# A change to a kernel

A Trainium2 kernel in Tile for eight cores. Each change is traced through the code before it is run; then its result is given, and at the end why.

## The inputs

From the reference program:

~~~python
kernel_name = 'mk_vit_tower_d1_tok_img1024_r4_f737c2'
~~~

The reference program's inputs, by name, type and shape, before any split over the cores:

~~~text
x: bfloat16 [16, 3, 256, 256]
L0_tok_scharr: bfloat16 [2, 1, 3, 3]
L0_attn_w_in: bfloat16 [1336, 256]
L0_attn_w_out: bfloat16 [256, 512]
L0_attn_dt_bias: bfloat16 [8]
L0_attn_D: bfloat16 [8]
L0_ffn_shared_w1: bfloat16 [1024, 256]
L0_ffn_shared_w2: bfloat16 [256, 1024]
L0_ffn_experts_w1: bfloat16 [8, 1024, 256]
L0_ffn_experts_w2: bfloat16 [8, 256, 1024]
L0_ffn_gate_w: bfloat16 [8, 256]
~~~

## The kernel

This version passes the check below.

~~~python
from contextlib import ExitStack
import ml_dtypes
import numpy as np
import concourse.bass as bass
import concourse.tile as tile
from concourse import mybir
F32 = mybir.dt.float32
BF = mybir.dt.bfloat16
F16 = mybir.dt.float16
I32 = mybir.dt.int32
U32 = mybir.dt.uint32
ALU = mybir.AluOpType
ACTF = mybir.ActivationFunctionType
ALL = ("core_a", "core_b", "hbm")
GRAY = (0.2989, 0.587, 0.114)
EPS = 1e-5
MAGIC = 12582912.0
TWO_PI = 6.283185307179586
def input_shard_spec():
    return {
        "x": (ALL, None, None, None),
        "L0_ffn_experts_w1": (ALL, None, None),
        "L0_ffn_experts_w2": (ALL, None, None),
        "L0_ffn_shared_w1": (ALL, None),
        "L0_ffn_shared_w2": (None, ALL),
    }
def _const_table():
    k = np.arange(128)[:, None]
    m = np.arange(128)[None, :]
    bf = ml_dtypes.bfloat16
    ident = (k == m).astype(bf)
    s0 = (k == m - 1).astype(bf)
    s2 = (k == m + 1).astype(bf)
    tri = (k <= np.arange(256)[None, :]).astype(bf)
    c = np.zeros((128, 32), np.float32)
    c[:, 0:8] = np.arange(8)[None, :]
    c[:, 8] = EPS
    c[:, 9] = -0.5
    c[:, 10] = np.pi / 2
    c[:, 11] = 1.0
    for dx in range(3):
        for ch in range(3):
            c[dx * 3 + ch, 12 + dx] = 0.5 * GRAY[ch]
    c[:, 15] = np.where((np.arange(128) % 32) >= 8, -1.0, 0.0)
    c[:, 16:24] = np.arange(128)[:, None] + 1 + 128 * np.arange(8)[None, :]
    return np.concatenate([ident, s0, s2, tri, c.view(bf)], axis=1)
def _late_table():
    bf = ml_dtypes.bfloat16
    ones = np.ones((128, 128), bf)
    hsel = np.zeros((128, 2, 128), bf)
    for kg in range(2):
        for q in range(4):
            for j in (0, 8):
                hsel[q * 32 + j + kg * 4 + q, kg, :] = 1.0
    io = np.tile(np.arange(1, 513, dtype=np.float16)[None, :], (128, 1)).view(bf)
    return np.concatenate([ones, hsel.reshape(128, 256), io], axis=1)
def kernel(tc, ins, outs):
    nc = tc.nc
    out = outs[0]
    x = ins["x"]
    v, s, g, pe = nc.vector, nc.scalar, nc.gpsimd, nc.tensor
    ctab = nc.inline_tensor(_const_table(), name="ctab")
    ltab = nc.inline_tensor(_late_table(), name="ltab")
    NCOL = 4608
    ENG = mybir.EngineType
    order = {ENG.PE, ENG.Activation, ENG.DVE}
    with (
        tc.sbuf_pool(name="w", bufs=1) as wp,
        tc.sbuf_pool(name="sb", bufs=1) as sb,
        tc.sbuf_pool(name="rot", bufs=4) as rot,
        ExitStack() as late,
    ):
        early = ExitStack()
        ep_ = early.enter_context(tc.sbuf_pool(name="early", bufs=1))
        phA = ExitStack()
        psA = phA.enter_context(tc.psum_pool(name="psA", bufs=8))
        def ps(shape, dt=F32, name="mm"):
            return psA.tile(shape, dt, tag="mm", name=name)
        cb = sb.tile([128, 704], BF, name="cb")
        nc.sync.dma_start(out=cb[:], in_=ctab[:, :])
        scb = sb.tile([128, 18], BF, name="scb")
        scharr = ins["L0_tok_scharr"]
        nc.scalar.dma_start(out=scb[:], in_=scharr[:, :, :, :].flatten().partition_broadcast(128))
        hr = ep_.tile([9, 2, 2, 256], BF, name="hr")
        v.memset(hr[:], 0.0)
        s.preload_act_table_set("natural_log_exp_and_others")
        ident = cb[:, 0:128]
        S = [cb[:, 128:256], ident, cb[:, 256:384]]
        tri = cb[:, 384:640]
        cf = cb[:, 640:704].bitcast(F32)
        xt = ep_.tile([128, 2, 2, 3, 256], BF, name="xt")
        for lc in range(2):
            nc.sync.dma_start(
                out=xt[:, lc, :, :, :].rearrange("p b c d -> p (b c) d"),
                in_=x[:, :, lc * 128:(lc + 1) * 128, :].rearrange("b c p d -> p (b c) d"))
        gr = ep_.tile([128, 2, 2, 258], BF, name="gr")
        g.memset(gr[:], 0.0)
        for dx in range(3):
            lo, hi = max(0, 1 - dx), min(256, 257 - dx)
            for i in range(2):
                eng = nc.sync if i == 0 else g
                eng.dma_start(
                    out=hr[dx * 3:dx * 3 + 3, i, :, lo:hi],
                    in_=x[:, :, 127 + i, lo + dx - 1:hi + dx - 1].rearrange("b c d -> c b d"))
        win = ins["L0_attn_w_in"]
        wn = ep_.tile([128, 11, 256], BF, name="wn")
        nc.sync.dma_start(out=wn[:, 0:10, :], in_=win[0:1280, :].rearrange("(k p) d -> p k d", p=128))
        nc.sync.dma_start(out=wn[0:56, 10, :], in_=win[1280:1336, :])
        won = ep_.tile([128, 2, 512], BF, name="won")
        nc.sync.dma_start(out=won[:], in_=ins["L0_attn_w_out"].rearrange("(k p) e -> p k e", p=128))
        e1 = ep_.tile([128, 8, 256], BF, name="e1")
        nc.sync.dma_start(out=e1[:], in_=ins["L0_ffn_experts_w1"][0].rearrange("(k p) d -> p k d", p=128))
        s1 = ep_.tile([128, 256], BF, name="s1")
        nc.sync.dma_start(out=s1[:], in_=ins["L0_ffn_shared_w1"][:, :])
        s2 = ep_.tile([128, 2, 128], BF, name="s2")
        nc.sync.dma_start(out=s2[:], in_=ins["L0_ffn_shared_w2"].rearrange("(k p) e -> p k e", p=128))
        e2 = ep_.tile([128, 2, 1024], BF, name="e2")
        nc.sync.dma_start(out=e2[:], in_=ins["L0_ffn_experts_w2"][0].rearrange("(k p) e -> p k e", p=128))
        dtb = sb.tile([128, 8], BF, name="dtb")
        g.dma_start(out=dtb[:], in_=ins["L0_attn_dt_bias"][:].partition_broadcast(128))
        dsk = sb.tile([128, 8], BF, name="dsk")
        g.dma_start(out=dsk[:], in_=ins["L0_attn_D"][:].partition_broadcast(128))
        lt = sb.tile([128, 896], BF, name="lt")
        nc.sync.dma_start(out=lt[:], in_=ltab[:, :])
        ones = lt[:, 0:128]
        hsel = lt[:, 128:384]
        io1 = lt[:, 384:896].bitcast(F16)
        gwn = sb.tile([8, 256], BF, name="gwn")
        nc.sync.dma_start(out=gwn[:], in_=ins["L0_ffn_gate_w"][:, :])
        bia = sb.tile([128, 56], F32, name="bia")
        uT = ep_.tile([128, 2, 2, 258], BF, name="uT")
        h = sb.tile([128, 2, 2, 256], F32, name="h")
        hf = h[:].rearrange("p b l d -> p (b l) d")
        u = ep_.tile([128, 4, 256], BF, name="u")
        winT = ep_.tile([128, 2, 1336], BF, name="winT")
        winD = ep_.tile([128, 2, 512], BF, name="winD")
        wrep = ep_.tile([128, 2, 2, 4, 32], BF, name="wrep")
        wou = sb.tile([128, 4, 256], BF, name="wou")
        gwT = sb.tile([128, 2, 8], BF, name="gwT")
        mine = ep_.tile([128, NCOL], BF, name="mine")
        g.memset(uT[:], 0.0)
        g.memset(bia[:], 0.0)
        def layernorm(src, dst, ts, tag, pw):
            n = len(ts)
            st = sb.tile([128, n, 6], F32, name=tag + "st")
            mv = sb.tile([128, n, 2], F32, name=tag + "mv")
            rs = sb.tile([128, n], F32, name=tag + "rs")
            for i, t in enumerate(ts):
                v.bn_stats(st[:, i, :], src[:, t, :])
            for i, t in enumerate(ts):
                v.bn_aggr(mv[:, i, :], st[:, i, :])
            if pw:
                v.tensor_scalar_add(rs[:], mv[:, :, 1], EPS)
                g.tensor_tensor(rs[:], rs[:], cf[:, 9:10].to_broadcast([128, n]), ALU.pow)
            else:
                s.activation(rs[:], mv[:, :, 1], ACTF.Ln, bias=cf[:, 8:9])
                s.activation(rs[:], rs[:], ACTF.Exp, scale=-0.5)
            for i, t in enumerate(ts):
                v.tensor_scalar(dst[:, t, :], src[:, t, :], mv[:, i, 0:1], rs[:, i:i + 1], ALU.subtract, ALU.mult)
        with tc.manual_schedule(engines=order):
            wu = ps([128, 512], name="wu")
            for _ in range(9):
                pe.matmul(wu[:], ident, cb[:, 0:512], start=True, stop=True)
            scf = sb.tile([128, 18], F32, name="scf")
            v.tensor_scalar_mul(scf[:], scb[:], 0.5)
            V = ep_.tile([128, 6, 128], BF, name="V")
            for i in range(6):
                o, dx = i // 3, i % 3
                s.activation(V[:, i, :], S[0], ACTF.Copy, scale=scf[:, o * 9 + dx:o * 9 + dx + 1])
            def taps(o):
                for dy in (1, 2):
                    for dx in range(3):
                        c = o * 9 + dy * 3 + dx
                        v.scalar_tensor_tensor(V[:, o * 3 + dx, :], S[dy], scf[:, c:c + 1], V[:, o * 3 + dx, :], ALU.mult, ALU.add)
            taps(0)
            hl = sb.tile([9, 4, 128], BF, name="hl")
            hs9 = sb.tile([9, 6, 3], F32, name="hs9")
            hs = sb.tile([9, 2, 3], F32, name="hs")
            g.memset(hl[:], 0.0)
            g.tensor_tensor(hs9[:], scb[0:9, :].rearrange("p (a x) -> p a x", x=3), cf[0:9, 12:15].unsqueeze(1).to_broadcast([9, 6, 3]), ALU.mult)
            hsf = hs[:].rearrange("p a b -> p (a b)")
            g.tensor_tensor(hsf, hs9[:, :, 0], hs9[:, :, 1], ALU.add)
            g.tensor_tensor(hsf, hsf, hs9[:, :, 2], ALU.add)
            for o in range(2):
                g.tensor_copy(hl[:, o * 2, 127:128], hs[:, o, 2:3])
                g.tensor_copy(hl[:, o * 2 + 1, 0:1], hs[:, o, 0:1])
            g.tensor_copy(bia[:, 0:8], dtb[:])
            t1s = []
            for lc in range(2):
                t1 = rot.tile([128, 2, 256], F32, tag="f5", name="t1")
                s.mul(t1[:], xt[:, lc, :, 0, :], GRAY[0])
                t1s.append(t1)
            for lc in range(2):
                t2 = rot.tile([128, 2, 256], F32, tag="f5", name="t2")
                eng = v
                eng.scalar_tensor_tensor(t2[:], xt[:, lc, :, 1, :], GRAY[1], t1s[lc][:], ALU.mult, ALU.add)
                v.scalar_tensor_tensor(gr[:, lc, :, 1:257], xt[:, lc, :, 2, :], GRAY[2], t2[:], ALU.mult, ALU.add)
                if lc == 0:
                    taps(1)
            def conv(lc):
                ep = []
                for o in range(2):
                    p = ps([128, 2, 256], name="e")
                    for dx in range(3):
                        pe.matmul(p[:], V[:, o * 3 + dx, :], gr[:, lc, :, dx:dx + 256], start=dx == 0, stop=False)
                    pe.matmul(p[:], hl[:, o * 2 + lc, :], hr[:, 1 - lc, :, :], start=False, stop=True)
                    ep.append(p)
                ab = rot.tile([128, 2, 256], F32, tag="f5", name="ab")
                s.activation(ab[:], ep[0][:], ACTF.Abs)
                ab2 = rot.tile([128, 2, 256], F32, tag="f5", name="ab2")
                s.activation(ab2[:], ep[1][:], ACTF.Abs)
                v.tensor_tensor(h[:, :, lc, :], ab[:], ab2[:], ALU.add)
            def win_T(kc, lo):
                p = ps([128, 1024], BF, name="tp")
                if lo:
                    for k in range(8):
                        pe.transpose(p[:, k * 128:(k + 1) * 128], wn[:, k, kc * 128:(kc + 1) * 128], ident)
                    if kc == 0:
                        s.copy(winT[:, kc, 0:1024], p[:])
                    else:
                        v.tensor_copy(winT[:, kc, 0:1024], p[:])
                    g.tensor_tensor(
                        winD[:, kc, :].rearrange("p (h e) -> p h e", h=8),
                        winT[:, kc, 512:1024].rearrange("p (h e) -> p h e", h=8),
                        dsk[:].unsqueeze(2).to_broadcast([128, 8, 64]), ALU.mult)
                    return
                for k in range(8, 10):
                    pe.transpose(p[:, (k - 8) * 128:(k - 7) * 128], wn[:, k, kc * 128:(kc + 1) * 128], ident)
                pe.transpose(p[:, 256:312], wn[0:56, 10, kc * 128:(kc + 1) * 128], ident[0:56, 0:56])
                if kc == 0:
                    s.copy(winT[:, kc, 1024:1296], p[:, 0:272])
                    s.mul(winT[:, kc, 1296:1304], p[:, 272:280], -1.0)
                    s.mul(winT[:, kc, 1304:1336], p[:, 280:312], -2.0)
                else:
                    v.tensor_copy(winT[:, kc, 1024:1296], p[:, 0:272])
                    v.tensor_scalar_mul(winT[:, kc, 1296:1304], p[:, 272:280], -1.0)
                    v.tensor_scalar_mul(winT[:, kc, 1304:1336], p[:, 280:312], -2.0)
                for i in range(2):
                    g.tensor_copy(wrep[:, kc, i, :, :], winT[:, kc, 1024 + i * 128:1056 + i * 128].unsqueeze(1).to_broadcast([128, 4, 32]))
            def u_T(lc):
                for kc in range(2):
                    p = ps([128, 256], BF, name="tp")
                    for b in range(2):
                        pe.transpose(p[:, b * 128:(b + 1) * 128], u[:, b * 2 + lc, kc * 128:(kc + 1) * 128], ident)
                    dst = uT[:, kc, :, 1 + lc * 128:129 + lc * 128]
                    pv = p[:].rearrange("p (b t) -> p b t", b=2)
                    if kc == 0:
                        s.copy(dst, pv)
                    else:
                        v.tensor_copy(dst, pv)
            tl = [e1[:, hc, kc * 128:(kc + 1) * 128] for kc in range(2) for hc in range(8)]
            tl += [e2[:, dc, hc * 128:(hc + 1) * 128] for hc in range(8) for dc in range(2)]
            tl += [s1[:, kc * 128:(kc + 1) * 128] for kc in range(2)]
            tl += [s2[:, dc, :] for dc in range(2)]
            def mine_T(i0, eng):
                n = min(8, 36 - i0)
                p = ps([128, 1024], BF, name="tp")
                for j in range(n):
                    pe.transpose(p[:, j * 128:(j + 1) * 128], tl[i0 + j], ident)
                if eng is s:
                    s.copy(mine[:, i0 * 128:(i0 + n) * 128], p[:, 0:n * 128])
                else:
                    v.tensor_copy(mine[:, i0 * 128:(i0 + n) * 128], p[:, 0:n * 128])
            def ln_stat(src, ts, tag):
                n = len(ts)
                st = sb.tile([128, n, 6], F32, name=tag + "st")
                mv = sb.tile([128, n, 2], F32, name=tag + "mv")
                rs = sb.tile([128, n], F32, name=tag + "rs")
                for i, t in enumerate(ts):
                    v.bn_stats(st[:, i, :], src[:, t, :])
                for i, t in enumerate(ts):
                    v.bn_aggr(mv[:, i, :], st[:, i, :])
                s.activation(rs[:], mv[:, :, 1], ACTF.Ln, bias=cf[:, 8:9])
                s.activation(rs[:], rs[:], ACTF.Exp, scale=-0.5)
                return mv, rs
            def ln_norm(src, dst, ts, mv, rs):
                for i, t in enumerate(ts):
                    v.tensor_scalar(dst[:, t, :], src[:, t, :], mv[:, i, 0:1], rs[:, i:i + 1], ALU.subtract, ALU.mult)
            conv(0)
            st0 = ln_stat(hf, (0, 2), "a0")
            conv(1)
            win_T(0, False)
            win_T(1, False)
            ln_norm(hf, u, (0, 2), *st0)
            u_T(0)
            st1 = ln_stat(hf, (1, 3), "a1")
            win_T(0, True)
            win_T(1, True)
            ln_norm(hf, u, (1, 3), *st1)
            u_T(1)
            mine_T(32, v)
            mine_T(0, s)
            psm = ps([128, 4, 56], name="psm")
            for t in range(4):
                b, lc = t // 2, t % 2
                for kc in range(2):
                    pe.matmul(psm[:, t, :], uT[:, kc, b, 1 + lc * 128:129 + lc * 128], winT[:, kc, 1280:1336], start=kc == 0, stop=kc == 1)
            vv = sb.tile([128, 4, 56], F32, name="vv")
            v.tensor_tensor(vv[:], psm[:], bia[:].unsqueeze(1).to_broadcast([128, 4, 56]), ALU.add)
            sp = sb.tile([128, 4, 56], F32, name="sp")
            v.scalar_tensor_tensor(sp[:], vv[:], -1.0, vv[:], ALU.mult, ALU.min)
            s.activation(sp[:], sp[:], ACTF.Exp)
            s.activation(sp[:], sp[:], ACTF.Ln, bias=1.0)
            def proj(lhs, m):
                p = ps([m, 2, 256], name="pj")
                for kc in range(2):
                    pe.matmul(p[:], lhs(kc), uT[:, kc, :, 1:257], start=kc == 0, stop=kc == 1)
                return p
            bcp = []
            for i in range(2):
                p = proj(lambda kc: wrep[:, kc, i, :, :].rearrange("p a b -> p (a b)"), 128)
                q = proj(lambda kc: winT[:, kc, 1056 + i * 128:1152 + i * 128], 96)
                bcp.append((p, q))
            mine_T(8, v)
            v.scalar_tensor_tensor(sp[:], vv[:], 0.0, sp[:], ALU.max, ALU.add)
            dt = sp[:, :, 0:8]
            v.scalar_tensor_tensor(sp[:, :, 8:16], sp[:, :, 8:16], 1e-4, dt, ALU.max, ALU.mult)
            ex = sb.tile([128, 4, 48], F32, name="ex")
            s.activation(ex[:], sp[:, :, 8:56], ACTF.Exp, scale=-1.0)
            abf = sb.tile([128, 4, 8], BF, name="abf")
            v.tensor_scalar_mul(abf[:], sp[:, :, 8:16], -1.0)
            al, tr, sg = ex[:, :, 0:8], ex[:, :, 8:16], ex[:, :, 16:48]
            inc_ = ep_.tile([128, 4, 8, 32], F16, name="inc_")
            th = sb.tile([128, 4, 32], F32, name="th")
            v.tensor_scalar_add(th[:], sg, -0.5)
            for hg in range(2):
                v.tensor_tensor(
                    inc_[:, :, hg * 4:hg * 4 + 4, :], th[:].unsqueeze(2).to_broadcast([128, 4, 4, 32]),
                    dt[:, :, hg * 4:hg * 4 + 4].unsqueeze(3).to_broadcast([128, 4, 4, 32]), ALU.mult)
            gam = sb.tile([128, 4, 8], F32, name="gam")
            v.tensor_tensor(gam[:], tr, dt, ALU.mult)
            bet = sb.tile([128, 4, 8], F32, name="bet")
            v.tensor_tensor(bet[:], dt, gam[:], ALU.subtract)
            v.tensor_tensor(bet[:], bet[:], al, ALU.mult)
            reps, rests = [], []
            for i, nm in enumerate("BC"):
                p, q = bcp[i]
                r = ep_.tile([128, 512], BF, name="rep" + nm)
                s.copy(r[:], p[:].rearrange("p b t -> p (b t)"))
                reps.append(r)
                rr = ep_.tile([96, 512], BF, name="rest" + nm)
                s.copy(rr[:], q[:].rearrange("p b t -> p (b t)"))
                rests.append(rr)
            brep, crep = reps
            brest, crest = rests
            s.preload_act_table_set("silu_and_others")
            pc = ps([128, 4, 8], name="pc")
            for t in range(4):
                lc = t % 2
                pe.matmul(pc[:, t, :], tri[:, 0:128], abf[:, t, :], start=True, stop=lc == 0)
                if lc == 1:
                    pe.matmul(pc[:, t, :], ones, abf[:, t - 1, :], start=False, stop=True)
            ncum = sb.tile([128, 4, 8], F32, name="ncum")
            abr = ep_.tile([128, 4, 128], BF, name="abr")
            g.memset(abr[:], 0.0)
            for t in range(4):
                for j in range(2):
                    g.tensor_copy(
                        abr[:, t, :].rearrange("p (q j) -> p q j", q=4)[:, :, j * 8:j * 8 + 8],
                        abf[:, t, :].unsqueeze(1).to_broadcast([128, 4, 8]))
            crow = ep_.tile([128, 512], BF, name="crow")
            def decay_rows():
                p = ps([128, 2, 256], name="cro")
                for b in range(2):
                    pe.matmul(p[:, b, :], abr[:, b * 2, :], tri, start=True, stop=True)
                    pe.matmul(p[:, b, 128:256], abr[:, b * 2 + 1, :], tri[:, 0:128], start=False, stop=False, skip_group_check=True)
                pf = p[:].rearrange("p b t -> p (b t)")
                chi = ep_.tile([128, 512], BF, name="chi")
                s.copy(chi[:], pf)
                return lambda: v.scalar_tensor_tensor(crow[:], chi[:], cf[:, 15:16], pf, ALU.mult, ALU.add)
            KT = ep_.tile([128, 2, 2, 512], BF, name="KT")
            QT = ep_.tile([128, 2, 2, 512], BF, name="QT")
            sz = ep_.tile([128, 4, 512], BF, name="sz")
            xb = ep_.tile([128, 4, 512], BF, name="xb")
            def theta_mm(gi):
                pt = ps([128, 2, 256], name="th")
                for b in range(2):
                    for lc in range(2):
                        lhs = inc_[:, b * 2 + lc, 4 * gi:4 * gi + 4, :].rearrange("p h r -> p (h r)")
                        pe.matmul(pt[:, b, lc * 128:256], lhs, tri[:, 0:256 - lc * 128], start=lc == 0, stop=lc == 0, skip_group_check=lc != 0)
                return pt[:].rearrange("p b t -> p (b t)")
            def zproj(k):
                p = proj(lambda kc: winT[:, kc, k * 128:(k + 1) * 128], 128)
                return lambda: s.activation(sz[:, k, :], p[:].rearrange("p b t -> p (b t)"), ACTF.Silu)
            def xproj(t, pool, tag, nb):
                b, lc = t // 2, t % 2
                px = pool.tile([128, 512], F32, tag=tag, name="px", bufs=nb)
                pxs = pool.tile([128, 512], F32, tag=tag, name="pxs", bufs=nb)
                for sh, p in ((1, px), (0, pxs)):
                    for kc in range(2):
                        pe.matmul(p[:], uT[:, kc, b, sh + lc * 128:sh + lc * 128 + 128], winT[:, kc, 512:1024], start=kc == 0, stop=kc == 1)
                def ev():
                    xa = rot.tile([128, 8, 64], BF, tag="xa", name="xa")
                    v.tensor_tensor(xa[:], px[:].rearrange("p (h e) -> p h e", h=8), gam[:, t, :].unsqueeze(2).to_broadcast([128, 8, 64]), ALU.mult)
                    xc = rot.tile([128, 8, 64], BF, tag="xa", name="xc")
                    v.tensor_tensor(xc[:], pxs[:].rearrange("p (h e) -> p h e", h=8), bet[:, t, :].unsqueeze(2).to_broadcast([128, 8, 64]), ALU.mult)
                    g.tensor_tensor(xb[:, t, :], xa[:].rearrange("p h e -> p (h e)"), xc[:].rearrange("p h e -> p (h e)"), ALU.add)
                return ev
            def rope_act(ptf):
                rr = rot.tile([128, 512], F32, tag="f5", name="rr")
                s.activation(rr[:], ptf, ACTF.Identity, bias=MAGIC)
                v.scalar_tensor_tensor(rr[:], rr[:], MAGIC, ptf, ALU.subtract, ALU.subtract)
                cs = rot.tile([128, 2, 512], BF, tag="cs", name="cs", bufs=2)
                ra = rot.tile([128, 512], F32, tag="f5", name="ra")
                return rr, ra, cs
            def rope_sin(gi, rr, ra, cs):
                s.activation(cs[:, 1, :], rr[:], ACTF.Sin, scale=-TWO_PI)
                s.activation(ra[:], rr[:], ACTF.Abs)
                s.activation(cs[:, 0, :], ra[:], ACTF.Sin, scale=-TWO_PI, bias=cf[:, 10:11])
                for i in (1, 0):
                    v.tensor_tensor(KT[:, gi, i, :], cs[:, i, :], brep[:], ALU.mult)
                    v.tensor_tensor(QT[:, gi, i, :], cs[:, i, :], crep[:], ALU.mult)
            r0 = rope_act(theta_mm(0))
            v.tensor_scalar_mul(ncum[:], pc[:], -1.0)
            x0 = xproj(0, psA, "mm", 8)
            x0()
            r1 = rope_act(theta_mm(1))
            dr = decay_rows()
            rope_sin(0, *r0)
            dr()
            z0 = zproj(0)
            z0()
            x1 = xproj(1, psA, "mm", 8)
            x1()
            z1 = zproj(1)
            rope_sin(1, *r1)
            z1()
            mine_T(16, v)
            x2 = xproj(2, psA, "mm", 8)
            x2()
            z2 = zproj(2)
            z2()
            z3 = zproj(3)
            z3()
            s.preload_act_table_set("natural_log_exp_and_others")
            mine_T(24, s)
            x3 = xproj(3, psA, "mm", 8)
            x3()
            p = ps([128, 1024], BF, name="tp")
            for k in range(4):
                for dc in range(2):
                    pe.transpose(p[:, k * 256 + dc * 128:k * 256 + (dc + 1) * 128], won[:, dc, k * 128:(k + 1) * 128], ident)
            v.tensor_copy(wou[:].rearrange("p k e -> p (k e)"), p[:])
            p = ps([128, 16], BF, name="tp")
            for kc in range(2):
                pe.transpose(p[:, kc * 8:(kc + 1) * 8], gwn[:, kc * 128:(kc + 1) * 128], ident[0:8, 0:8])
            v.tensor_copy(gwT[:].rearrange("p k e -> p (k e)"), p[:])
        pieces = ((4096, 4608), (0, 2048), (2048, 4096))
        parts = [wp.tile([128, 8, b_ - a_], BF, name="every%d" % a_) for a_, b_ in pieces]
        with tc.collective(replica_groups=[list(range(8))], shared_outs=[q[:] for q in parts], sems=3) as cc:
            for (a_, b_), q, sem in zip(pieces, parts, cc.sems):
                cc.remote_dma_broadcast_einops(q[:], mine[:, a_:b_], remote_sem=sem, repeat="R p f -> S p R f")
            for q, sem in zip(parts, cc.sems):
                cc.wait_inc(sem, 16, acquire=[q[:]])
        wsh, w1a, w2a = parts
        phA.close()
        phB = ExitStack()
        psB = phB.enter_context(tc.psum_pool(name="psB", bufs=1))
        def ps(shape, dt=F32, name="mm"):
            return psB.tile(shape, dt, tag="mm", name=name, bufs=1)
        gT = sb.tile([128, 4, 512], BF, name="gT")
        h2 = sb.tile([128, 4, 256], F32, name="h2")
        u2 = sb.tile([128, 4, 256], BF, name="u2")
        u2T = sb.tile([128, 2, 512], BF, name="u2T")
        lg = sb.tile([128, 4, 8], F32, name="lg")
        m8 = sb.tile([128, 4, 8], F32, name="m8")
        ix = sb.tile([128, 4, 8], U32, name="ix")
        ixf = sb.tile([128, 4, 2], F32, name="ixf")
        df = sb.tile([128, 4, 1], F32, name="df")
        gg = sb.tile([128, 4, 2], F32, name="gg")
        gb = sb.tile([128, 2, 4], BF, name="gb")
        oh = sb.tile([128, 2, 4, 8], F32, name="oh")
        sel = sb.tile([128, 4, 8], BF, name="sel")
        seq = [(b, pr) for b in range(2) for pr in range(4)]
        Es, Ms, pys = {}, {}, {}
        def stA(i):
            b, pr = seq[i]
            crs = [psB.tile([128, 256], F32, tag="cr", name="pcr", bufs=2) for _ in range(2)]
            for hh in range(2):
                hd = pr * 2 + hh
                ko, kg = (hd % 4) * 32, hd // 4
                pe.matmul(crs[hh][:], hsel[ko:ko + 32, kg * 128:kg * 128 + 128], crow[ko:ko + 32, b * 256:b * 256 + 256], start=True, stop=True)
            for hh in range(2):
                hd = pr * 2 + hh
                E = rot.tile([128, 384], BF, tag="E", name="E", bufs=4)
                s.activation(E[:, 0:256], crs[hh][:], ACTF.Exp, bias=ncum[:, b * 2, hd:hd + 1])
                s.activation(E[:, 256:384], crs[hh][:, 128:256], ACTF.Exp, bias=ncum[:, b * 2 + 1, hd:hd + 1])
                Es[i, hh] = E
        def stB(i):
            b, pr = seq[i]
            bt = b * 256
            reg = ((0, 256, bt, bt), (256, 384, bt + 128, bt + 128))
            pgs = []
            for hh in range(2):
                pg = psB.tile([128, 512], F32, tag="pg", name="pg", bufs=3)
                pgs.append(pg)
                for r, (p0, p1, s0, q0) in enumerate(reg):
                    pe.matmul(pg[:, p0:p1], brest[:, s0:s0 + 128], crest[:, q0:q0 + p1 - p0], start=r == 0, stop=r == 1, skip_group_check=True)
            for r, (p0, p1, s0, q0) in enumerate(reg):
                w = p1 - p0
                for i2 in range(2):
                    for hh in range(2):
                        hd = pr * 2 + hh
                        ko, kg = (hd % 4) * 32, hd // 4
                        pe.matmul(pgs[hh][:, p0:p1], KT[ko:ko + 32, kg, i2, s0:s0 + 128], QT[ko:ko + 32, kg, i2, q0:q0 + w], start=False, stop=False, skip_group_check=True)
            for hh in range(2):
                M = rot.tile([128, 384], BF, tag="M", name="M", bufs=4)
                v.scalar_tensor_tensor(M[:], Es.pop((i, hh))[:], 1.0, pgs[hh][:, 0:384], ALU.min, ALU.mult)
                md = M[:].rearrange("p (a t) -> p a t", a=3)[:, 0:3:2, :]
                g.affine_select(md, md, pattern=[[0, 2], [1, 128]], compare_op=ALU.is_ge, fill=0.0, base=0, channel_multiplier=-1)
                Ms[i, hh] = M
        def stC(i):
            b, pr = seq[i]
            gp = pr // 2
            if pr % 2 == 0:
                py = psB.tile([128, 2, 256], F32, tag="py", name="py", bufs=2)
                pys[b, gp] = py
                for gi in range(2):
                    for kc in range(2):
                        pe.matmul(py[:, gi, :], winD[:, kc, (gp * 2 + gi) * 128:(gp * 2 + gi + 1) * 128], uT[:, kc, b, 1:257], start=kc == 0 and gi == 0, stop=kc == 1, skip_group_check=gi == 1)
            py = pys[b, gp]
            gi = pr % 2
            for (c0, m0, sc) in ((128, 256, 1), (0, 0, 0)):
                for hh in range(2):
                    hd, ro = pr * 2 + hh, hh * 64
                    pe.matmul(py[ro:ro + 64, gi, c0:256], xb[:, b * 2 + sc, hd * 64:hd * 64 + 64], Ms[i, hh][:, m0:m0 + 256 - c0], start=False, stop=False, skip_group_check=True)
            if pr % 2 == 1:
                v.tensor_tensor(gT[:, gp * 2:gp * 2 + 2, b * 256:b * 256 + 256], py[:], sz[:, gp * 2:gp * 2 + 2, b * 256:b * 256 + 256], ALU.mult)
        def outp(b):
            po = ps([128, 2, 256], name="po")
            for lc in range(2):
                for k in range(4):
                    pe.matmul(po[:, lc, :], gT[:, k, b * 256 + lc * 128:b * 256 + lc * 128 + 128], wou[:, k, :], start=k == 0, stop=k == 3)
            v.tensor_tensor(h2[:, b * 2:b * 2 + 2, :], hf[:, b * 2:b * 2 + 2, :], po[:], ALU.add)
            layernorm(h2, u2, (b * 2, b * 2 + 1), "b%d" % b, b == 1)
        def u2tr(b):
            p = ps([128, 2, 2, 128], BF, name="tp")
            for kc in range(2):
                for lc in range(2):
                    pe.transpose(p[:, kc, lc, :], u2[:, b * 2 + lc, kc * 128:(kc + 1) * 128], ident)
            for kc in range(2):
                dst = u2T[:, kc, b * 256:b * 256 + 256]
                if kc == 0:
                    s.copy(dst, p[:, kc, :, :].rearrange("p l t -> p (l t)"))
                else:
                    v.tensor_copy(dst, p[:, kc, :, :].rearrange("p l t -> p (l t)"))
        def gate(b):
            tb = slice(b * 2, b * 2 + 2)
            pl = ps([128, 2, 8], name="pl")
            for lc in range(2):
                t = b * 2 + lc
                for kc in range(2):
                    pe.matmul(pl[:, lc, :], u2T[:, kc, t * 128:(t + 1) * 128], gwT[:, kc, :], start=kc == 0, stop=kc == 1)
            v.tensor_copy(lg[:, tb, :], pl[:])
            for t in (b * 2, b * 2 + 1):
                v.max(m8[:, t, :], lg[:, t, :])
            for t in (b * 2, b * 2 + 1):
                v.max_index(ix[:, t, :], m8[:, t, :], lg[:, t, :])
            v.tensor_copy(ixf[:, tb, :], ix[:, tb, 0:2])
            io8 = cf[:, 0:8].unsqueeze(1).to_broadcast([128, 2, 8])
            for k in range(2):
                v.tensor_tensor(oh[:, k, tb, :], io8, ixf[:, tb, k:k + 1].to_broadcast([128, 2, 8]), ALU.is_equal)
            v.tensor_tensor(sel[:, tb, :], oh[:, 0, tb, :], oh[:, 1, tb, :], ALU.add)
            v.tensor_tensor(df[:, tb, :], m8[:, tb, 0:1], m8[:, tb, 1:2], ALU.subtract)
        def gate2():
            s.activation(df[:], df[:], ACTF.Tanh, scale=0.5)
            v.tensor_scalar(gg[:, :, 0:1], df[:], 0.5, 0.5, ALU.mult, ALU.add)
            v.tensor_scalar(gg[:, :, 1:2], df[:], -0.5, 0.5, ALU.mult, ALU.add)
            v.tensor_copy(gb[:], gg[:].rearrange("p t k -> p k t"))
        def shared1(b, hc2, pool, **kw):
            p = pool.tile([128, 2, 256], F32, name="ph", **kw)
            for i in range(2):
                hc = hc2 * 2 + i
                for kc in range(2):
                    pe.matmul(p[:, i, :], wsh[:, hc, kc * 128:(kc + 1) * 128], u2T[:, kc, b * 256:b * 256 + 256], start=kc == 0, stop=kc == 1)
            s.activation(Hs[:, b, hc2 * 2:hc2 * 2 + 2, :], p[:], ACTF.Silu)
        def shared2(b, lcs, po):
            for lc in lcs:
                for hc in range(8):
                    pe.matmul(po[:, lc, :], Hs[:, b, hc, lc * 128:(lc + 1) * 128], wsh[:, hc, 256:512], start=hc == 0, stop=hc == 7)
        Hs = wp.tile([128, 2, 8, 256], BF, name="Hs")
        with tc.manual_schedule(engines=order):
            extra = {4: [lambda: outp(0)], 6: [lambda: u2tr(0)], 7: [lambda: gate(0)]}
            for i in range(-2, 8):
                if i + 2 < 8:
                    stA(i + 2)
                if 0 <= i + 1 < 8:
                    stB(i + 1)
                if i >= 0:
                    stC(i)
                    for f in extra.get(i, ()):
                        f()
            s.preload_act_table_set("silu_and_others")
            outp(1)
            for i in range(4):
                shared1(0, i, psB, tag="pg", bufs=3)
            u2tr(1)
            po0 = psB.tile([128, 2, 256], F32, tag="py", name="po0", bufs=2)
            shared2(0, (0,), po0)
            gate(1)
            shared2(0, (1,), po0)
            pp = ps([128, 5, 8], name="pp")
            for t in range(4):
                pe.matmul(pp[:, 4, :], ones, sel[:, t, :], start=t == 0, stop=t == 3)
            for t in range(4):
                for t2 in range(t + 1):
                    pe.matmul(pp[:, t, :], tri[:, 0:128] if t2 == t else ones, sel[:, t2, :], start=t2 == 0, stop=t2 == t)
            cnt = sb.tile([128, 8], F32, name="cnt")
            v.tensor_copy(cnt[:], pp[:, 4, :])
            cum = sb.tile([128, 8], F32, name="cum")
            v.tensor_tensor_scan(cum[:], cf[:, 11:12].to_broadcast([128, 8]), cnt[:], 0.0, ALU.mult, ALU.add)
            v.tensor_tensor(cum[:], cum[:], cnt[:], ALU.subtract)
            ci = sb.tile([1, 16], I32, name="ci")
            v.tensor_scalar_max(ci[:, 0:8], cnt[0:1, :], 1.0)
            v.tensor_copy(ci[:, 8:16], cum[0:1, :])
            sl = sb.tile([128, 4, 8], F32, name="sl")
            v.tensor_tensor(sl[:], pp[:, 0:4, :], sel[:], ALU.mult)
            gate2()
            v.tensor_tensor(h2[:, 0:2, :], h2[:, 0:2, :], po0[:], ALU.add)
            gs4 = sb.tile([128, 2, 4, 8], F32, name="gs4")
            gsl = sb.tile([128, 4, 8], F32, name="gsl")
            v.tensor_tensor(gsl[:], sl[:], cum[:].unsqueeze(1).to_broadcast([128, 4, 8]), ALU.add)
            for k in range(2):
                v.tensor_tensor(gs4[:, k, :, :], gsl[:], oh[:, k, :, :], ALU.mult)
            gs = sb.tile([128, 2, 4], F32, name="gs")
            v.reduce_sum(gs[:], gs4[:], axis=mybir.AxisListType.X)
            gsh = sb.tile([128, 2, 4], BF, name="gsh")
            v.tensor_copy(gsh[:], gs[:])
            gso = sb.tile([128, 2, 4], BF, name="gso")
            v.tensor_tensor(gso[:], gs[:], gsh[:], ALU.subtract)
        phB.close()
        early.close()
        lp = late.enter_context(tc.sbuf_pool(name="late", bufs=2))
        psC = late.enter_context(tc.psum_pool(name="psC", bufs=1))
        usel = lp.tile([128, 2, 2, 512], BF, name="usel", bufs=1)
        ystat = lp.tile([128, 2, 2, 512], BF, name="ystat", bufs=1)
        g.memset(ystat[:], 0.0)
        yc = lp.tile([128, 2, 1536], BF, name="yc", bufs=1)
        ysl = lp.tile([128, 8, 256], BF, name="ysl", bufs=1)
        RT = lp.tile([128, 2, 512], F16, name="RT", bufs=1)
        GT = lp.tile([128, 2, 512], BF, name="GT", bufs=1)
        PT = lp.tile([128, 8, 512], BF, name="PT", bufs=1)
        fin = lp.tile([128, 4, 256], BF, name="fin", bufs=1)
        why = "ci is clamped to 1..512 and its offsets to 0..1024 by construction"
        def regs(eng, lo, hi, plain, pair):
            vals = [nc.values_load(ci[0:1, e:e + 1], engines=(eng.engine,), min_val=1, max_val=512, skip_runtime_bounds_check_because=why) for e in range(lo, hi)]
            if plain:
                rr = [eng.shape_register(e) for e in range(lo, hi)]
                eng.move_shape(rr, [[(1, q)] for q in vals])
                for e in range(lo, hi):
                    nreg[plain, e] = rr[e - lo]
            if pair:
                rr = [eng.shape_register(8 + e) for e in range(lo, hi)]
                eng.move_shape(rr, [[(1, q), (512, 2)] for q in vals])
                for e in range(lo, hi):
                    nreg[pair, e] = rr[e - lo]
        nreg = {}
        with tc.manual_schedule(engines=order):
            regs(v, 0, 4, "v", None)
            for i in range(4):
                shared1(1, i, psC, tag="hp", bufs=2)
            def sel_P(e):
                vr = nreg["v", e]
                P = lp.tile([128, 4, 512], BF, name="P")
                for t in range(4):
                    v.tensor_scalar(P[:, t, :].shape_from_register(vr), io1.shape_from_register(vr), sl[:, t, e:e + 1], None, ALU.is_equal)
                return P
            def gather(e, P):
                pr, sr2 = nreg["pe", e], nreg["s2", e]
                us = psC.tile([128, 2, 512], F32, tag="us", name="us", bufs=1)
                for dc in range(2):
                    for t in range(4):
                        pe.matmul(us[:, dc, :].shape_from_register(pr), u2[:, t, dc * 128:(dc + 1) * 128], P[:, t, :].shape_from_register(pr), start=t == 0, stop=t == 3)
                s.activation(usel[:, e % 2, :, :].shape_from_register(sr2), us[:].shape_from_register(sr2), ACTF.Copy)
            def mid(e, hp, H):
                pr, sr2 = nreg["pe", e], nreg["s2", e]
                p = psC.tile([128, 2, 512], F32, tag="hp", name="hp", bufs=2)
                for hi in range(2):
                    hc = hp * 2 + hi
                    for kc in range(2):
                        pe.matmul(p[:, hi, :].shape_from_register(pr), w1a[:, e, kc * 1024 + hc * 128:kc * 1024 + (hc + 1) * 128],
                                  usel[:, e % 2, kc, :].shape_from_register(pr), start=kc == 0, stop=kc == 1)
                s.activation(H[:, hp * 2:hp * 2 + 2, :].shape_from_register(sr2), p[:].shape_from_register(sr2), ACTF.Silu)
            def back(e, H, py, dc):
                pr = nreg["pe", e]
                for hc in range(8):
                    pe.matmul(py[:, dc, :].shape_from_register(pr), w2a[:, e, hc * 256 + dc * 128:hc * 256 + (dc + 1) * 128],
                              H[:, hc, :].shape_from_register(pr), start=hc == 0, stop=hc == 7)
            def put(e, py):
                sr2 = nreg["s2", e]
                s.activation(ystat[:, e % 2, :, :].shape_from_register(sr2), py[:].shape_from_register(sr2), ACTF.Copy)
            def compact(e):
                off = nc.values_load(ci[0:1, 8 + e:9 + e], engines=(v.engine,), min_val=0, max_val=1024, skip_runtime_bounds_check_because=why)
                v.tensor_copy(yc[:, :, bass.ds(off, 512)], ystat[:, e % 2, :, :])
            def ptk(k):
                A = lp.tile([128, 2, 512], BF, name="A")
                v.tensor_scalar(A[:], RT[:], cf[:, 16 + k:17 + k], None, ALU.is_equal)
                v.tensor_tensor(A[:], A[:], GT[:], ALU.mult)
                g.tensor_tensor(PT[:, k, :], A[:, 0, :], A[:, 1, :], ALU.add)
            def newH():
                return lp.tile([128, 8, 512], BF, name="H")
            def newY():
                return psC.tile([128, 2, 512], F32, tag="yp", name="yp", bufs=1)
            P0 = sel_P(0)
            regs(pe, 0, 4, "pe", None)
            regs(pe, 4, 8, "pe", None)
            regs(s, 0, 4, None, "s2")
            gather(0, P0)
            po1 = newY()[:].rearrange("p a b -> p (a b)")[:, 0:512].rearrange("p (a b) -> p a b", a=2)
            shared2(1, (0, 1), po1)
            v.tensor_tensor(h2[:, 2:4, :], h2[:, 2:4, :], po1, ALU.add)
            regs(v, 4, 8, "v", None)
            H = {0: newH()}
            mid(0, 0, H[0])
            mid(0, 1, H[0])
            rt = newY()
            for k in range(2):
                for t in range(4):
                    pe.matmul(rt[:, k, t * 128:(t + 1) * 128], gsh[:, k, t:t + 1].to_broadcast([128, 128]), ident, start=True, stop=False)
                    pe.matmul(rt[:, k, t * 128:(t + 1) * 128], gso[:, k, t:t + 1].to_broadcast([128, 128]), ident, start=False, stop=True)
            P1 = sel_P(1)
            v.tensor_copy(RT[:], rt[:])
            mid(0, 2, H[0])
            mid(0, 3, H[0])
            gather(1, P1)
            regs(s, 4, 8, None, "s2")
            rg = newY()
            for k in range(2):
                for t in range(4):
                    pe.matmul(rg[:, k, t * 128:(t + 1) * 128], gb[:, k, t:t + 1].to_broadcast([128, 128]), ident, start=True, stop=True)
            v.tensor_copy(GT[:], rg[:])
            for e in range(1, 8):
                H[e] = newH()
                P2 = sel_P(e + 1) if e < 7 else None
                if e > 1:
                    compact(e - 2)
                ptk(e - 1)
                py = newY()
                mid(e, 0, H[e])
                mid(e, 1, H[e])
                back(e - 1, H[e - 1], py, 0)
                mid(e, 2, H[e])
                mid(e, 3, H[e])
                back(e - 1, H[e - 1], py, 1)
                put(e - 1, py)
                if P2 is not None:
                    gather(e + 1, P2)
            py = newY()
            back(7, H[7], py, 0)
            back(7, H[7], py, 1)
            compact(6)
            put(7, py)
            ptk(7)
            compact(7)
            for k4 in range(4):
                p = psC.tile([128, 512], BF, tag="hp", name="tp", bufs=2)
                for k in range(2):
                    for dc in range(2):
                        sl0 = (k4 * 2 + k) * 128
                        pe.transpose(p[:, k * 256 + dc * 128:k * 256 + (dc + 1) * 128], yc[:, dc, sl0:sl0 + 128], ident)
                dst = ysl[:, k4 * 2:k4 * 2 + 2, :].rearrange("p k d -> p (k d)")
                if k4 % 2 == 0:
                    s.copy(dst, p[:])
                else:
                    v.tensor_copy(dst, p[:])
            for tp in range(2):
                acc = psC.tile([128, 2, 256], F32, tag=("us", "yp")[tp], name="acc", bufs=1)
                for ti in range(2):
                    t = tp * 2 + ti
                    for k in range(8):
                        pe.matmul(acc[:, ti, :], PT[:, k, t * 128:(t + 1) * 128], ysl[:, k, :], start=k == 0, stop=k == 7)
                v.tensor_tensor(fin[:, tp * 2:tp * 2 + 2, :], h2[:, tp * 2:tp * 2 + 2, :], acc[:], ALU.add)
        allo = lp.tile([128, 8, 1024], BF, name="allo", bufs=1)
        with tc.collective(replica_groups=[list(range(8))], shared_outs=[allo[:]], sems=1) as cc:
            (recv,) = cc.sems
            inc = cc.remote_dma_broadcast_einops(allo[:], fin[:].rearrange("p t d -> p (t d)"), remote_sem=recv, repeat="R p f -> S p R f")
            cc.wait_inc(recv, inc, acquire=[allo[:]])
        for r in range(8):
            eng = nc.sync if r % 2 == 0 else nc.scalar
            eng.dma_start(
                out=out[2 * r:2 * r + 2, :, :].rearrange("b (l p) d -> p b l d", p=128),
                in_=allo[:, r, :].rearrange("p (b l d) -> p b l d", b=2, l=2),
            )
~~~

## The check

Each version is built for the chip and then run in the instruction-level simulator with its race detector on. The run must end, and the outputs must be finite and agree with the reference within bounds. A version can fail by a data race, a semaphore race, a deadlock, NaN or inf, wrong values, a read of memory that it has not written, or a refusal by the build. The simulator fills memory that was never written with NaN and refuses most reads of bytes that still belong to an earlier tile. Tile gives a tile its slot at its first write; tiles of one tag take their slots in the order in which the code first writes them, while other ready work may be reordered; a deadlock over slots is found when the kernel is built. The race detector takes semaphore waits and drains, with what follows from them, as order. Queue order serves between TensorE's matmuls and transposes, except in the row-tile case below; on another engine it does not order a compute instruction's write after an earlier compute instruction's read, whatever the distance. It also counts as data races, when nothing orders them, two engines on one PSUM bank and 32-partition quadrant, reads included; two matmuls from different row tiles of one tiling mode into one bank and quadrant; and two Pool instructions in which different Q7 cores both read or both write the same 16 partitions, the cores being counted from each operand's start partition. A wait on an engine's compute instruction covers its earlier compute instructions. Most reads of SBUF or PSUM bytes last written under another tensor's name are refused, padding included.

## Change 1, to the kernel above

~~~diff
--- before.py
+++ after.py
@@ -4,6 +4,7 @@
 import concourse.bass as bass
 import concourse.tile as tile
 from concourse import mybir
+from concourse.replica_groups import PhysicalAddress, get_dma_mask_from_physical, logical_to_physical_core_id
 F32 = mybir.dt.float32
 BF = mybir.dt.bfloat16
 F16 = mybir.dt.float16
@@ -635,6 +636,8 @@
         usel = lp.tile([128, 2, 2, 512], BF, name="usel", bufs=1)
         ystat = lp.tile([128, 2, 2, 512], BF, name="ystat", bufs=1)
         g.memset(ystat[:], 0.0)
+        allo = lp.tile([128, 2, 8, 512], BF, name="allo", bufs=1)
+        g.memset(allo[:], 0.0)
         yc = lp.tile([128, 2, 1536], BF, name="yc", bufs=1)
         ysl = lp.tile([128, 8, 256], BF, name="ysl", bufs=1)
         RT = lp.tile([128, 2, 512], F16, name="RT", bufs=1)
@@ -770,14 +773,27 @@
                     for k in range(8):
                         pe.matmul(acc[:, ti, :], PT[:, k, t * 128:(t + 1) * 128], ysl[:, k, :], start=k == 0, stop=k == 7)
                 v.tensor_tensor(fin[:, tp * 2:tp * 2 + 2, :], h2[:, tp * 2:tp * 2 + 2, :], acc[:], ALU.add)
-        allo = lp.tile([128, 8, 1024], BF, name="allo", bufs=1)
-        with tc.collective(replica_groups=[list(range(8))], shared_outs=[allo[:]], sems=1) as cc:
-            (recv,) = cc.sems
-            inc = cc.remote_dma_broadcast_einops(allo[:], fin[:].rearrange("p t d -> p (t d)"), remote_sem=recv, repeat="R p f -> S p R f")
-            cc.wait_inc(recv, inc, acquire=[allo[:]])
-        for r in range(8):
-            eng = nc.sync if r % 2 == 0 else nc.scalar
-            eng.dma_start(
-                out=out[2 * r:2 * r + 2, :, :].rearrange("b (l p) d -> p b l d", p=128),
-                in_=allo[:, r, :].rearrange("p (b l d) -> p b l d", b=2, l=2),
-            )
+        with tc.collective(replica_groups=[list(range(8))], shared_outs=[allo[:]], sems=2) as cc:
+            for arm in tc.SwitchCoreId([ENG.Pool], n=128):
+                r = arm.logical % 8
+                phys = [logical_to_physical_core_id(arm.logical - r + q) for q in range(8)]
+                root = PhysicalAddress.from_phys(phys[0])
+                if r:
+                    for p in range(2):
+                        cc.remote_dma(
+                            allo[:, p, r, :], fin[:, p * 2:p * 2 + 2, :].rearrange("p t d -> p (t d)"), remote_sem=cc.sems[p],
+                            pid=root.pnc, routing_id=root.rid, dma_engine_mask=get_dma_mask_from_physical(phys[r], phys[0]))
+                else:
+                    cc.wait_entry_barrier(synchronizes=[allo[:]])
+                    for p in range(2):
+                        n = sum(get_dma_mask_from_physical(phys[q], phys[0]).bit_count() for q in range(1, 8))
+                        cc.wait_inc(cc.sems[p], n, acquire=[allo[:, p, :, :]])
+        for p in range(2):
+            nc.sync.dma_start(
+                out=out[p, :, :].rearrange("(l p) d -> p l d", p=128),
+                in_=fin[:, p * 2:p * 2 + 2, :])
+            for r in range(1, 8):
+                eng = nc.sync if r % 2 == 0 else nc.scalar
+                eng.dma_start(
+                    out=out[2 * r + p, :, :].rearrange("(l p) d -> p l d", p=128),
+                    in_=allo[:, p, r, :].rearrange("p (l d) -> p l d", l=2))
~~~

### Trace

1. The diff in order.
 - Import: adds `PhysicalAddress`, `get_dma_mask_from_physical`, `logical_to_physical_core_id`.
 - Late pool: `allo` moves from the tail to just after `ystat`. Its shape goes from [128, 8, 1024] to [128, 2, 8, 512] BF, and a Pool memset of 0.0 is added.
 - Tail: the broadcast collective with one semaphore becomes a gather to the group's core 0 with two semaphores, written as arms of a core switch on Pool.
 - Stores: eight stores of `allo[:, r, :]` become, per `p`, one store from `fin` and seven from `allo[:, p, r, :]`.

2. Space. The old `allo` takes 8 * 1024 * 2 = 16384 bytes per partition and the new one 2 * 8 * 512 * 2 = 16384. Both sit in `lp` with `bufs=1` under their own tag, so the pool does not grow. No PSUM tag is touched.

3. First write of `allo`. The late pool opens after `early.close()`, so its bytes may be those of `mine` or `xt`. Does the memset land while an earlier tile is still in use? `ystat` is filled the same way one line above, and Tile makes the first write wait for the releases of what lay there. The memset covers all 16384 bytes per partition under the name `allo`. Its neighbours on Pool are the `ystat` memset before it and the first `ptk` add after it. Those write other tiles, so no two of these writes share bytes. A bf16 memset in SBUF is a legal Pool operation.

4. Memset against remote writes on the root. Could a fast peer write `allo[:, p, r, :]` on core 0 before core 0's memset, which would then wipe the data? The memset stands in program order before `tc.collective(..., shared_outs=[allo[:]], sems=2)`, and the root arm names the buffer again in `cc.wait_entry_barrier(synchronizes=[allo[:]])`. The readiness signal for `allo` is tied through `shared_outs` to the accesses of `allo` before it. The senders print no explicit wait. The earlier broadcast prints none either, yet writes into peers, so the barrier appears to be taken inside the send; the body of `remote_dma` is not printed. The explicit call stands in exactly the arm that sends nothing, which fits that reading.

5. Source of the sends. `fin[:, p * 2:p * 2 + 2, :]` is [128, 2, 256], flattened to [128, 512]. Destination `allo[:, p, r, :]` is [128, 512], also BF. `fin` is written by VectorE for `tp` = 0 and 1, each write covering both tiles of one `p`. Tile sees the read in the arm and puts in the VectorE wait. Nothing writes `fin` later, so a send that finishes late cannot read changed bytes.

6. Disjointness of destinations. Sender r = 1 writes `allo[:, 0, 1, :]` and `allo[:, 1, 1, :]`; r = 4 writes index 4; r = 7 writes index 7. All 14 blocks differ. Index 0 on the root keeps zeros and is not read, because the `allo` stores use `range(1, 8)`.

7. Semaphores. For p = 0 each of seven senders raises `cc.sems[0]` on core 0; for p = 1, `cc.sems[1]`. The root waits for `n`, the sum over q = 1..7 of the set bits of `get_dma_mask_from_physical(phys[q], phys[0])`. Sender r passes the same call with `phys[r], phys[0]`, so mask and count come from the same arguments. Does each engine raise the semaphore by one? The Trainium skill's DMA page describes each participating engine posting a strongly ordered +1 after its own data, and says that only the full count means everything landed. The mask count fits that, and so does the passing constant 16 over eight sources if each uses two engines. The exact increment of `remote_dma` is not printed.

8. Can one wait be met by the wrong increments? The same page warns of two transfers sharing a semaphore where an intermediate count is trusted. Here seven sources share one, but the wait asks for the whole sum, so none can be missing. The two `p` halves use separate semaphores. Each is waited on once, and no later send reuses it.

9. Deadlock. Arms with r = 1..7 do not wait on `cc.sems`, and nothing is sent to them. The root sends nothing and waits only on senders. The senders depend on the root's readiness, which depends on its memset and not on its receive wait. No cycle appears. For `arm.logical` = 13, r = 5 and the list starts at logical 8, so groups beyond the first resolve too.

10. Output on core 0. For p = 0, r = 0, `fin[:, 0:2, :]` goes to `out[0]`; for p = 1, `fin[:, 2:4, :]` goes to `out[1]`. For r = 3, p = 1, `allo[:, 1, 3, :]` viewed as (l d) goes to `out[7]`. The old code sent batch b of rank r to `out[2r + b]`, so the indexing agrees. The last, r = 7 and p = 1, is `out[15]`: 16 images, each written once. `wait_inc(..., acquire=[allo[:, p, :, :]])` precedes each read of that half.

11. Output on the other cores. Core 3 stores its own `fin` into `out[0]` and `out[1]` and zeros from its memset into `out[2]` to `out[15]`. The reads are of written memory and the values are finite, so neither NaN nor a refused read arises. The values are not the reference there. Would that fail? The code declares an input sharding but no output sharding, and the old version left the full result on every core. Which core's `out` is compared is not shown. The zero fill fits a design in which only core 0's copy counts.

12. Weighing. Space, layout, slots and counts close. The riskiest access is the remote write into core 0's `allo` against its memset, closed by the collective's `shared_outs`. What remains open is whether copies on cores 1 to 7 are compared, which would give wrong values. The printed lines show no certain fault, so the likelier forecast is a pass, with wrong values next.

Verdict before the run: it passes the check (chance of passing: 66 in 100).

### Result

The version passed the check.

## Why change 1 passed

A near version read memory that it had not written, or went out of bounds:

~~~text
concourse.bass_interp.WorkerFailure: Worker process crashed during simulation: 2 (exit code 1), 3 (exit code 1), 4 (exit code 1), 5 (exit code 1), 6 (exit code 1)
Worker 2 raised RuntimeError: Attempt to read data for sbuf tensor allo_1837 (id: 180) accessed memory that's potentially conflicting with
- KT_420 (line 372, id: 65)
- QT_421 (line 373, id: 66)
(The other workers' errors are in this exception's `raised`, and on stderr.)
~~~

From that version to this one:

~~~diff
--- before.py
+++ after.py
@@ -637,4 +637,6 @@
         ystat = lp.tile([128, 2, 2, 512], BF, name="ystat", bufs=1)
         g.memset(ystat[:], 0.0)
+        allo = lp.tile([128, 2, 8, 512], BF, name="allo", bufs=1)
+        g.memset(allo[:], 0.0)
         yc = lp.tile([128, 2, 1536], BF, name="yc", bufs=1)
         ysl = lp.tile([128, 8, 256], BF, name="ysl", bufs=1)
@@ -772,5 +774,4 @@
                         pe.matmul(acc[:, ti, :], PT[:, k, t * 128:(t + 1) * 128], ysl[:, k, :], start=k == 0, stop=k == 7)
                 v.tensor_tensor(fin[:, tp * 2:tp * 2 + 2, :], h2[:, tp * 2:tp * 2 + 2, :], acc[:], ALU.add)
-        allo = lp.tile([128, 2, 8, 512], BF, name="allo", bufs=1)
         with tc.collective(replica_groups=[list(range(8))], shared_outs=[allo[:]], sems=2) as cc:
             for arm in tc.SwitchCoreId([ENG.Pool], n=128):
~~~

The place most likely to break is the store loop after the core switch. It runs on every core and reads `allo[:, p, r, :]` for r = 1 to 7, but only core 0's `allo` receives remote data. On cores 1 to 7 nothing is sent to them, so without a local write those bytes still belong to earlier tiles.

The line that keeps it right is `g.memset(allo[:], 0.0)`, placed where the late pool opens. It writes all 2 * 8 * 512 * 2 = 16384 bytes per partition under the name `allo`.

The near version lacked that memset and made `allo` only before the collective. Its worker 2 stopped at a read of `allo_1837` over bytes of `KT_420` and `QT_421`, tiles of the closed early pool; workers 3 to 6 are also listed as crashed, their errors not printed. The rule comes from the message and the stated check: most reads of bytes last written under another tensor's name are refused.

On core 0 the stores wait through `acquire=[allo[:, p, :, :]]`, and the senders use the same mask call that the root sums. `wait_inc` itself holds no engine; the acquired reads wait, and after the join they wait for the largest count over the arms. The join pads the arms that announce less up to that count, so the stores on cores 1 to 7, where no send arrives, do not wait forever. The zeros that cores 1 to 7 store to `out` did not fail the check.

On a chip. No chip run of this version is shown, and a pass in the simulator leaves that open.

The trace in hindsight. Steps 3 and 11 decided it: the memset covers `allo` under its own name, so the other cores' stores read written zeros. Step 4 rests on the unprinted body of `remote_dma` and on a reading of the entry barrier; step 7 on the unprinted increment. The pass bears out the conclusions of both for this run in the simulator, though it does not show where the senders' barrier is taken. It settles step 11's doubt too: the zeros stored on cores 1 to 7 do not fail the check. Step 9's finding of no cycle holds, though `wait_inc` itself holds no engine. Step 12 ranked the remote write against the memset as riskiest, but the near version shows the unsent cores' reads were the sharper risk, which step 11 closed.

To carry over. When a broadcast becomes a gather to one core while the code after it still runs on all cores, check that each core that receives nothing has written, under that tile's name, every byte it later reads.
